# A change to a kernel

A Trainium2 kernel in Tile. Each change is traced through the code before it is run; then its result is given, and at the end why.

## The inputs

The reference program's inputs, by name, type and shape:

~~~text
x: float32 [4, 512, 512]
ctx_1024: float32 [4, 512, 256]
mask_BxS2_bf1: bool [4, 512]
L0_attn_Wq_w: float32 [512, 512]
L0_attn_Wq_b: float32 [512]
L0_attn_Wk_w: float32 [32, 512]
L0_attn_Wk_b: float32 [32]
L0_attn_Wv_w: float32 [32, 512]
L0_attn_Wv_b: float32 [32]
L0_xattn_Wq: float32 [128, 256]
L0_xattn_bq: float32 [128]
L0_xattn_Wk: float32 [128, 256]
L0_xattn_bk: float32 [128]
L0_ffn_gate_up_packed: int32 [2816, 64]
L0_ffn_gate_up_scales: float16 [4, 2816]
L0_ffn_down_packed: int32 [512, 176]
L0_ffn_down_scales: float16 [11, 512]
L1_attn_Wqkv_w: float32 [1536, 512]
L1_attn_Wqkv_b: float32 [1536]
L1_attn_out_w: float32 [512, 512]
L1_attn_out_b: float32 [512]
L1_xattn_Wq: float32 [512, 2048]
L1_xattn_Wk: float32 [256, 1024]
L1_xattn_Wv: float32 [256, 1024]
L1_xattn_Wo: float32 [2048, 512]
L1_ffn_Wr: float32 [32, 512]
L1_ffn_U: float32 [32, 512, 16]
L1_ffn_V: float32 [32, 16, 512]
L1_ffn_attr: float32 [32, 32]
L1_ffn_Wa: float32 [1, 32]
~~~

## The kernel

This version passes the check below. Parts that the changes do not touch are left out, as marked.

~~~python
# ... lines 1 to 3 stand in the diff
import concourse.tile as tile
from concourse import mybir
from concourse.masks import make_identity
from concourse._compat import with_exitstack
F32 = mybir.dt.float32
F32R = mybir.dt.float32r
F16 = mybir.dt.float16
BF16 = mybir.dt.bfloat16
U16 = mybir.dt.uint16
# ... lines 13 to 16 left out
AX = mybir.AxisListType
P = 128
NB = 4
S = 512
D = 512
QT = S // P
KC = D // P
NH = 16
HD = 32
HG = P // HD
CD = 256
CC = CD // P
FI = 1408
NI = FI // P
XH = 128
NS = 32
R = 16
LN_EPS = 1e-5
RMS_EPS = 1e-6
BIG = 1e30
TBUFS = 57
WBUFS = 11
# ... lines 39 to 46 stand in the diff
    nc = tc.nc
    PSUM = bass.MemoryType.PSUM
    base = ctx.enter_context(tc.tile_pool(name="base", bufs=1))
    small = ctx.enter_context(tc.tile_pool(name="small", bufs=4))
# ... lines 51 to 57 stand in the diff
            nc.sync.dma_start(x[:, b * QT + t, :], a["x"][b, t * P : (t + 1) * P, :])
    cols = base.tile([P, 19], F32, name="cols")
    nc.scalar.dma_start(cols, a["cols"])
    mask8 = base.tile([P, NB * QT], U8, name="mask8")
    nc.scalar.dma_start(mask8, a["mask_col"])
    ident = base.tile([P, P], F32, name="ident")
    make_identity(nc, ident)
    identr = base.tile([P, P], F32R, name="identr")
    nc.vector.tensor_copy(identr, ident)
    ones = base.tile([P, HD], F32, name="ones")
    nc.gpsimd.memset(ones, 1.0)
    mhalf = base.tile([P, QT], F32, name="mhalf")
    nc.gpsimd.memset(mhalf, -0.5)
    shift = base.tile([P, 1], I32, name="shift")
    nc.gpsimd.iota(shift, pattern=[[0, 1]], base=0, channel_multiplier=1)
    nc.vector.tensor_scalar(shift, shift, 3, 2, ALU.bitwise_and, ALU.logical_shift_left)
    nc.vector.tensor_scalar(shift, shift, 12, None, ALU.bitwise_xor)
    desc_i = base.tile([P, NS], I32, name="desc_i")
    nc.gpsimd.iota(desc_i, pattern=[[-1, NS]], base=NS, channel_multiplier=0)
    desc = base.tile([P, NS], F32, name="desc")
    nc.vector.tensor_copy(desc, desc_i)
# ... lines 79 to 87 stand in the diff
        return tp_.tile(list(shape), dt, tag="t", name=name)
# ... lines 89 to 95 stand in the diff
                dst, lhsT=l, rhs=r, start=start and i == 0, stop=stop and i == len(pairs) - 1
            )
    def three(dst, pairs, start=True, stop=True):
        got = []
        for (lh, ll), (rh, rl) in pairs:
            got += [(lh, rh), (lh, rl), (ll, rh)]
# ... lines 102 to 141 stand in the diff
    def chunks(w):
        return w.rearrange("(c p) o -> p c o", p=P)
    def layernorm_T(t0, t1, b, before=None):
        st = {"hT": [None] * KC, "h": [None] * QT}
        def stats(t):
            if t == 0:
                st["mv"] = small.tile([P, QT, 2], F32, name="mv")
            s6 = small.tile([P, 6], F32, name="s6")
            nc.vector.bn_stats(s6, x[:, b * QT + t, :])
            nc.vector.bn_aggr(st["mv"][:, t, :], s6)
        def rstd():
            var = small.tile([P, QT], F32, name="var")
            nc.vector.tensor_scalar(var, st["mv"][:, :, 1], LN_EPS, None, ALU.add)
            st["rstd"] = small.tile([P, QT], F32, name="rstd")
            inv_sqrt(st["rstd"], var)
        def norm(t):
            h = st["h"][t] = T(name="h")
            nc.vector.tensor_scalar(
                h,
                x[:, b * QT + t, :],
                st["mv"][:, t, 0:1],
                st["rstd"][:, t : t + 1],
                ALU.subtract,
                ALU.mult,
            )
        def turn(c):
            tp = psum("pj")
            for t in range(QT):
# ... lines 170 to 178 stand in the diff
        cT = []
        def load(c):
# ... lines 181 to 187 stand in the diff
    def project(t0, t1, w, hT, n, done, tag="pj"):
        def whole():
            p = psum(tag)
# ... lines 191 to 207 stand in the diff
            sc = psum("sc")
# ... lines 209 to 229 stand in the diff
            nc.tensor.matmul(
                st,
                lhsT=keys(h)[0 : M0 + 2, tok(k)],
                rhs=u["qs"][h][0 : M0 + 2, :],
                start=True,
# ... lines 235 to 246 stand in the diff
            for h in range(HG):
                nc.tensor.matmul(
                    u["po"][h * HD : (h + 1) * HD, :],
                    lhsT=values(h, k),
                    rhs=u["pT"][k, h],
# ... lines 252 to 348 stand in the diff
            o = slice(j * FI + i * P, j * FI + (i + 1) * P)
            for c in range(KC):
                nc.sync.dma_start(
                    w[:, c * P : (c + 1) * P],
                    a["gu_packed"][c * HD : (c + 1) * HD, o]
                    .unsqueeze(1)
                    .to_broadcast([HD, 4, P]),
                )
            nc.sync.dma_start(
                sc.rearrange("p (c o) -> p c o", c=KC),
                a["gu_scales"][:, o].unsqueeze(0).to_broadcast([P, KC, P]),
            )
        else:
            nc.sync.dma_start(
                w,
# ... lines 364 to 387 stand in the diff
        t0 = now + b * per
        cT = context(t0 - 1.7 * per, b)
        u = {"qk": [None] * 2, "at": [None] * QT, "aT": [None] * QT}
        def both(pq, j, u=u):
            u["qk"][j] = pair(name="qk")
            split(u["qk"][j], pq, cols[:, 5 + j : 6 + j])
        for j in range(2):
            project(
                t0 - (1.35 - 0.15 * j) * per,
                t0 - (1.2 - 0.15 * j) * per,
                lambda k, j=j: wx(slice(k * 2 * P + j * P, k * 2 * P + (j + 1) * P)),
                cT,
                CC,
                lambda pq, j=j, both=both: both(pq, j),
            )
        def energies(t, u=u):
            sc = psum("sc")
            three(sc, [(at(u["qk"][0], ALL, tok(t)), at(u["qk"][1]))])
            nm = small.tile([P, 1], F32, name="nmx")
            nc.vector.tensor_reduce(nm, sc, AX.X, ALU.max, negate=True)
            e = u["at"][t] = T(name="at")
            den = small.tile([P, 1], F32, name="den")
            nc.scalar.activation(e, sc, AF.Exp, bias=nm, accum_out=den)
            rec = small.tile([P, 1], F32, name="rec")
            nc.vector.reciprocal(rec, den)
            nc.vector.tensor_scalar(e, e, rec, None, ALU.mult)
        def turn(k, u=u):
            tp = psum("st")
            for t in range(QT):
                nc.tensor.transpose(tp[:, tok(t)], u["at"][t][:, k * P : (k + 1) * P], ident)
            u["aT"][k] = pair(name="aT")
            split(u["aT"][k], tp)
        put(t0 - 0.9 * per, t0 - 0.5 * per, [lambda t=t, f=energies: f(t) for t in range(QT)])
# ... lines 421 to 427 stand in the diff
    now += NB * per
    per = PER_FF
    for b in range(NB):
        tb = now + b * (NI * per + GAP_FF)
        hT = layernorm_T(tb - 14, tb - 2, b)
        v = {}
        def inner(i, ws, hT=hT):
            st = {}
            def silu(pg):
                st["g"] = T(name="sg")
                nc.scalar.activation(st["g"], pg, AF.Silu, scale=4.0)
            def times(pu):
# ... lines 440 to 453 stand in the diff
            project(
                t0,
                t0 + per / 2,
                lambda k, w=ws[0]: w(slice(k * P, (k + 1) * P)),
                hT,
                KC,
                silu,
                tag="sc",
            )
            project(
                t0 + per / 2,
                t0 + per,
                lambda k, w=ws[1]: w(slice(k * P, (k + 1) * P)),
                hT,
                KC,
                times,
                tag="pj",
# ... lines 471 to 477 stand in the diff
            ss = small.tile([P, QT], F32, name="ss")
            for t in range(QT):
                sq = T(name="sq")
                nc.scalar.activation(sq, y[t], AF.Square, accum_out=ss[:, t : t + 1])
            ms = small.tile([P, QT], F32, name="ms")
            nc.vector.tensor_scalar(ms, ss, 1.0 / D, RMS_EPS / 256, ALU.mult, ALU.add)
            rr = small.tile([P, QT], F32, name="rr")
            inv_sqrt(rr, ms)
# ... lines 486 to 493 stand in the diff
    bias_row = {}
    def load_bias():
        bias_row["t"] = T(name="outb")
# ... lines 497 to 504 stand in the diff
        put(tb + 0.1 * per, tb + 2 * per, [lambda t=t, f=add_bias: f(t) for t in range(QT)])
        wv = [
            weight(
                tb + (0.9 + 0.1 * c) * per,
                ("v1", c),
                a["wqkv1"][c * P : (c + 1) * P, 2 * D : 3 * D],
                keep=True,
            )
            for c in range(KC)
        ]
        v = {}
        def values(k, v=v, hT=hT, wv=wv):
            pv = psum("pj")
            three(pv, [(at(hT[c], ALL, tok(k)), wv[c]()) for c in range(KC)])
            v[k] = T(name="v")
            nc.scalar.copy(v[k], pv)
        put(tb + 1.35 * per, tb + 2.0 * per, [lambda k=k, f=values: f(k) for k in range(QT)])
        oT = []
        for c in range(KC):
            t0 = now + (4 * b + c) * per
            u = {}
# ... lines 526 to 532 stand in the diff
                    keep=True,
                )
# ... lines 535 to 565 stand in the diff
                u,
# ... lines 567 to 572 stand in the diff
            weight(te - 12 + c, ("o1", c), a["wout1"][c * P : (c + 1) * P, :], keep=True)
            for c in range(KC)
        ]
        def project_out(t, b=b, oT=oT, wo=wo):
            po = psum("pj")
            three(po, [(at(oT[c], ALL, tok(t)), wo[c]()) for c in range(KC)])
            add_to_x(b * QT + t, po)
        put(te, te + 0.7 * per, [lambda t=t, f=project_out: f(t) for t in range(QT)])
    now += 16 * per
    per = PER_X1
    now += GAP_X1
    for b in range(NB):
        tb = now + NH * b * per
        cT = context(tb - 3.2 * per, b)
        hT = layernorm_T(tb - 1.9 * per, tb - 1.1 * per, b)
        mk = {}
        def mask_row(b=b, mk=mk):
            m8 = T(U8, name="m8")
            nc.sync.dma_start(m8, a["mask_row"][b : b + 1, :].to_broadcast([P, S]))
            mk["b"] = T(name="mb")
            nc.vector.tensor_scalar(mk["b"], m8, -1.0, BIG, ALU.add, ALU.mult)
        put(tb - 2 * per, tb - 2 * per, [mask_row])
        for g in range(4):
            tg = tb + 4 * g * per
            kv = {"k": [None] * 2, "v": [None] * 2}
            wk = weight(
                tg - 3.2 * per,
                ("xk", g),
                chunks(a["xwk1"][:, 2 * g * XH : 2 * (g + 1) * XH]),
                CC,
                keep=True,
            )
            wv = weight(
                tg - 2.6 * per,
                ("xv", g),
                chunks(a["xwv1"][:, 2 * g * XH : 2 * (g + 1) * XH]),
                CC,
                keep=True,
            )
            def keyed(pk, j, kv=kv):
                kv["k"][j] = pair(name="kT")
                split(kv["k"][j], pk)
            for j in range(2):
                project(
                    tg - (1.9 - 0.3 * j) * per,
                    tg - (1.6 - 0.3 * j) * per,
                    lambda k, j=j, wk=wk: wk(slice(k * 2 * XH + j * XH, k * 2 * XH + (j + 1) * XH)),
                    cT,
                    CC,
                    lambda pk, j=j, f=keyed: f(pk, j),
                )
            def values(k, kv=kv, cT=cT, wv=wv, b=b):
# ... lines 625 to 639 left out
            oT = []
            for i in range(4):
                h = 4 * g + i
                t0 = tg + i * per
                wq = weight(
# ... lines 645 to 648 left out
                    keep=True,
# ... lines 650 to 662 left out
                def score(t, u=u, kv=kv, i=i, mk=mk):
                    sc = psum("sc")
                    three(sc, [(at(u["q"], ALL, tok(t)), at(kv["k"][i // 2]))])
                    pe = u["pe"][t] = T(name="pe")
                    nm = small.tile([P, 1], F32, name="nmc", bufs=6)
# ... lines 668 to 670 left out
                    nms = small.tile([P, 1], F32, name="nmsc", bufs=6)
# ... lines 672 to 677 left out
                def scale(t, u=u):
# ... lines 679 to 682 left out
                def turn(k, u=u):
                    tp = psum("st")
                    for t in range(QT):
                        nc.tensor.transpose(
                            tp[:, tok(t)], u["pe"][t][:, k * P : (k + 1) * P], ident
                        )
                    u["pT"][k] = pair(name="pT")
                    split(u["pT"][k], tp)
                def weigh(k, u=u, kv=kv, i=i, oT=oT):
                    if k == 0:
                        u["po"] = psum("acc")
                    n0 = (i // 2) * XH
                    three(
                        u["po"],
                        [(at(kv["v"][k // 2], ALL, k % 2, slice(n0, n0 + XH)), at(u["pT"][k]))],
# ... lines 698 to 700 left out
                    if k == QT - 1:
                        o = pair(name="o")
                        split(o, u["po"])
                        oT.append(o)
                put(t0, t0 + per, [lambda t=t, f=score: f(t) for t in range(QT)])
                put(
                    t0 + 0.15 * per, t0 + 1.15 * per, [lambda t=t, f=scale: f(t) for t in range(QT)]
                )
                put(t0 + 1.25 * per, t0 + 1.75 * per, [lambda k=k, f=turn: f(k) for k in range(QT)])
                put(t0 + 1.6 * per, t0 + 2.2 * per, [lambda k=k, f=weigh: f(k) for k in range(QT)])
            te = tg + 5.5 * per
            wo = [
                weight(
# ... lines 714 to 716 left out
                    keep=True,
# ... lines 718 to 720 left out
            def project_out(t, b=b, oT=oT, wo=wo):
                po = psum("pj")
                three(po, [(at(oT[i], ALL, tok(t)), wo[i]()) for i in range(4)])
                add_to_x(b * QT + t, po)
            put(te, te + 2 * per, [lambda t=t, f=project_out: f(t) for t in range(QT)])
    now += NB * NH * per
    per = PER_R1
    now += GAP_R1
    r1 = {}
    def prepare():
        at_ = small.tile([P, NS * 32 + 32], F32, name="at_", bufs=1)
        nc.sync.dma_start(at_, a["attr"].to_broadcast([P, NS * 32 + 32]))
        at3 = at_[:, 0 : NS * 32].rearrange("p (s e) -> p s e", s=NS)
        nc.vector.tensor_tensor(
            at3, at3, at_[:, NS * 32 :].unsqueeze(1).to_broadcast([P, NS, 32]), ALU.mult
        )
        az = small.tile([P, NS], F32, name="az", bufs=1)
        nc.vector.tensor_reduce(az, at3, AX.X, ALU.add)
        r1["aw"] = small.tile([P, NS], F32, name="aw", bufs=1)
        nc.scalar.activation(r1["aw"], az, AF.Sigmoid)
        wrs = small.tile([P, KC, NS], F32, name="wrs", bufs=1)
        nc.sync.dma_start(wrs, chunks(a["wr1"]))
# ... lines 743 to 749 stand in the diff
    ]
    wrv = [
        weight(now - 6 + 2 * c, ("rv1", c), a["wrv1"][c * P : (c + 1) * P, :]) for c in range(KC)
    ]
    def wide(t1):
        return t1.unsqueeze(2).to_broadcast([P, QT, NS])
    def along(t1):
        return t1.unsqueeze(1).to_broadcast([P, QT, NS])
    def slots(name):
        return small.tile([P, QT, NS], F32, name=name, bufs=2)
# ... lines 760 to 762 left out
    def reduced(src, op):
        dst = small.tile([P, QT], F32, tag="red", name="red", bufs=8)
        nc.vector.tensor_reduce(dst, src, AX.X, op)
        return dst
    def first_max(src, m, name):
        e = tt(slots(name), src, wide(m), ALU.is_equal)
        tt(e, e, along(desc), ALU.mult)
        return tt(e, e, wide(reduced(e, ALU.max)), ALU.is_equal)
    for b in range(NB):
        t0 = now + b * per
        hT = layernorm_T(t0 - 2.1 * per, t0 - 1.5 * per, b)
        u = {"gu": [None] * QT, "gT": [None] * KC}
        def scores(p, u=u):
            u["scT"] = T(name="scT")
            nc.scalar.copy(u["scT"][0:NS, :], p[0:NS, :])
        def route_part(k, u=u, hT=hT, scores=scores):
            if k == 0:
                u["pst"] = psum("sc")
            three(u["pst"][0:NS, :], [(at(r1["wr"], ALL, k), at(hT[k]))], k == 0, k == KC - 1)
            if k == KC - 1:
                scores(u["pst"])
        put(t0 - 1.45 * per, t0 - 1.2 * per, [lambda k=k, f=route_part: f(k) for k in range(KC)])
        def gates(u=u):
            psc = psum("sc")[:, 0 : QT * NS].rearrange("p (t s) -> p t s", t=QT)
            for t in range(QT):
                nc.tensor.transpose(psc[:, t, :], u["scT"][0:NS, tok(t)], ident[0:NS, 0:NS])
            sc = slots("scn")
            nc.vector.tensor_copy(sc, psc)
            m1 = small.tile([P, QT], F32, name="m1")
            nc.vector.tensor_reduce(m1, sc, AX.X, ALU.max)
            o1 = first_max(sc, m1, "o1")
            rest = slots("rest")
            nc.vector.scalar_tensor_tensor(rest, o1, -3e38, sc, ALU.mult, ALU.add)
            o2 = first_max(rest, reduced(rest, ALU.max), "o2")
            tt(o1, o1, o2, ALU.add)
            e = tt(slots("e"), sc, wide(m1), ALU.subtract)
            nc.scalar.activation(e, e, AF.Exp)
            z = reduced(e, ALU.add)
            nc.vector.reciprocal(z, z)
            tt(e, e, wide(z), ALU.mult)
            tt(e, e, o1, ALU.mult)
            gs = reduced(e, ALU.add)
            nc.vector.tensor_scalar(gs, gs, 1e-8, None, ALU.add)
            nc.vector.reciprocal(gs, gs)
            tt(e, e, wide(gs), ALU.mult)
            gt = small.tile([P, QT], F32, name="gt")
            nc.vector.tensor_reduce(gt, tt(rest, e, along(r1["aw"]), ALU.mult), AX.X, ALU.add)
            nc.vector.tensor_scalar(gt, gt, 0.2, 0.9, ALU.mult, ALU.add)
# ... lines 811 to 817 stand in the diff
                gu.rearrange("p (s r) -> p s r", s=NS),
                pu.rearrange("p (s r) -> p s r", s=NS),
                u["e"][:, t, :].unsqueeze(2).to_broadcast([P, NS, R]),
                ALU.mult,
            )
        def turn(c, u=u):
            tp = psum("st")
            for t in range(QT):
                nc.tensor.transpose(tp[:, tok(t)], u["gu"][t][:, c * P : (c + 1) * P], ident)
            u["gT"][c] = pair(name="gT")
            split(u["gT"][c], tp)
        def outer(t, u=u, b=b):
            po = psum("pj")
            three(po, [(at(u["gT"][c], ALL, tok(t)), wrv[c]()) for c in range(KC)])
            res = T(name="res")
            nc.vector.scalar_tensor_tensor(
                res, po, u["gt"][:, t : t + 1], x[:, b * QT + t, :], ALU.mult, ALU.add
            )
            nc.sync.dma_start(out[b, t * P : (t + 1) * P, :], res)
# ... lines 837 to 843 stand in the diff
    def column(v):
        return np.asarray(v).reshape(-1, P).T
    def halves(v):
        return np.ascontiguousarray(v).view(np.uint16)
    i = {k: np.asarray(v) for k, v in i.items()}
# ... lines 849 to 851 left out
    got = {
        "x": i["x"],
        "ctxT": i["ctx_1024"].reshape(NB * S, CD).T,
        "mask_row": mask,
        "mask_col": mask.reshape(NB * QT, P).T,
        "cols": np.concatenate(
# ... lines 858 to 867 left out
        "wq0": i["L0_attn_Wq_w"].T,
        "wkv0": np.concatenate([kw, kw, kw, i["L0_attn_Wv_w"].T], axis=1),
# ... lines 870 to 885 left out
    return {k: np.ascontiguousarray(v) for k, v in got.items()}
def kernel(**inputs):
    import concourse.bacc as bacc
    from concourse.bass_utils import run_bass_kernel_spmd as run
    arrays = _layout(inputs)
    nc = bacc.Bacc("TRN2", target_bir_lowering=False, num_devices=1)
    args = {
        k: nc.dram_tensor(f"in_{k}", v.shape, mybir.dt.from_np(v.dtype), kind="ExternalInput").ap()
# ... lines 894 to 900 left out
~~~

## The check

Each version is built for the chip and then run in the instruction-level simulator with its race detector on. The run must end, and the outputs must be finite and agree with the reference within bounds. A version can fail by a data race, a semaphore race, a deadlock, NaN or inf, wrong values, a read of memory that it has not written, or a refusal by the build. The simulator fills memory that was never written with NaN and refuses most reads of bytes that still belong to an earlier tile. Tile gives a tile its slot at its first write; tiles of one tag take their slots in the order in which the code first writes them, while other ready work may be reordered; a deadlock over slots is found when the kernel is built.

## Change 1, to the kernel above

~~~diff
--- before.py
+++ after.py
@@ -1,3 +1,4 @@
+import heapq
 import math
 from contextlib import ExitStack
 import concourse.bass as bass
@@ -39,8 +40,15 @@
 START = 45.0
 PER_L0, PER_X0, PER_FF, PER_L1, PER_X1, PER_R1 = 16.5, 19.5, 7.8, 22.5, 13.5, 25.0
 GAP_FF, GAP_L1, GAP_X1, GAP_R1 = 2.0, 14.0, 20.0, 50.0
+A0, A1 = 2.8, 2.2
+BL0, BL1 = (2.0, 1.0), (1.5, 0.6)
+ADD0, ADD1 = 1, 0
+BANKS = {"pj": 2, "sc": 3, "st": 2, "acc": 1}
+Y = "acc", "st", "st", "sc"
+LN0, LN1 = 1.5, 1.5
+SUMS = 6.5
 LEAD_FF = 8.0
-DQ0 = 21
+LEAD_DQ = 18.0
 M0 = 96
 @with_exitstack
 def decoder_kernel(ctx: ExitStack, tc: tile.TileContext, a: dict, out: bass.AP):
@@ -51,7 +59,7 @@
     wp = ctx.enter_context(tc.tile_pool(name="weights", bufs=WBUFS))
     tp_ = ctx.enter_context(tc.tile_pool(name="tiles", bufs=TBUFS))
     dram = ctx.enter_context(tc.tile_pool(name="scratch", bufs=1, space=bass.MemoryType.DRAM))
-    ps = ctx.enter_context(tc.tile_pool(name="ps", bufs=2, space=PSUM))
+    ps = ctx.enter_context(tc.tile_pool(name="ps", bufs=1, space=PSUM))
     x = base.tile([P, NB * QT, D], F32, name="x")
     for b in range(NB):
         for t in range(QT):
@@ -79,9 +87,13 @@
     maskf = base.tile([P, NB * QT], F32, name="maskf")
     nc.vector.tensor_copy(maskf, mask8)
     plan = []
+    clock = {"now": 0.0, "n": 0}
     def put(t0, t1, fns):
         for j, fn in enumerate(fns):
-            plan.append((t0 + (t1 - t0) * (j + 0.5) / len(fns), len(plan), fn))
+            clock["n"] += 1
+            heapq.heappush(plan, (t0 + (t1 - t0) * (j + 0.5) / len(fns), clock["n"], fn))
+    def after(dt, fn):
+        put(clock["now"] + dt, clock["now"] + dt, [fn])
     def f32(t):
         return t.bitcast(F32)
     def T(dt=F32, shape=(P, S), name="t"):
@@ -89,7 +101,7 @@
     def pair(shape=(P, S), name="p"):
         return T(F32R, shape, name + "h"), T(F32R, shape, name + "l")
     def psum(tag):
-        return ps.tile([P, S], F32, tag=tag, name=tag)
+        return ps.tile([P, S], F32, tag=tag, name=tag, bufs=BANKS[tag])
     def mm(dst, pairs, start=True, stop=True):
         for i, (l, r) in enumerate(pairs):
             nc.tensor.matmul(
@@ -102,40 +114,54 @@
         mm(dst, got, start, stop)
     def at(pr, *ix):
         return pr[0][ix], pr[1][ix]
-    def split(pr, src, bias=None):
+    def split(pr, src, bias=None, dt=0.3):
         hi, lo = pr
-        if bias is None:
-            nc.scalar.copy(hi, src)
-            nc.vector.tensor_tensor(lo, src, f32(hi), ALU.subtract)
-        else:
-            nc.scalar.activation(hi, src, AF.Identity, bias=bias)
-            nc.vector.scalar_tensor_tensor(lo, src, bias, f32(hi), ALU.add, ALU.subtract)
-    def split_sbuf(pr, src):
+        def high():
+            if bias is None:
+                nc.scalar.copy(hi, src)
+            else:
+                nc.scalar.activation(hi, src, AF.Identity, bias=bias)
+        def low():
+            if bias is None:
+                nc.vector.tensor_tensor(lo, src, f32(hi), ALU.subtract)
+            else:
+                nc.vector.scalar_tensor_tensor(lo, src, bias, f32(hi), ALU.add, ALU.subtract)
+        after(dt, high)
+        after(dt + 0.7, low)
+    def split_sbuf(pr, src, dt):
         hi, lo = pr
-        nc.vector.tensor_copy(hi, src)
-        nc.gpsimd.tensor_tensor(lo, src, f32(hi), ALU.subtract)
+        after(dt, lambda: nc.vector.tensor_copy(hi, src))
+        after(dt + 0.8, lambda: nc.gpsimd.tensor_tensor(lo, src, f32(hi), ALU.subtract))
     def inv_sqrt(dst, src):
         nc.gpsimd.tensor_tensor(dst, src, mhalf, ALU.pow)
     def add_to_x(t, src):
         nc.vector.tensor_tensor(x[:, t, :], x[:, t, :], src, ALU.add)
     tok = lambda t: slice(t * P, (t + 1) * P)
     ALL = slice(None)
-    stored = {}
+    stored, early = {}, []
+    def split_weight(key, src, cols, keep=True):
+        w = wp.tile([P, 2, S], F32R, tag="w", name="w")
+        st = T(name="ws")
+        nc.sync.dma_start(st if cols is None else st.rearrange("p (c o) -> p c o", c=cols), src)
+        split_sbuf((w[:, 0, :], w[:, 1, :]), st, 3.5)
+        if keep:
+            stored[key] = dram.tile([P, 2, S], F32R, name=f"scr_{len(stored)}")
+            after(8, lambda: nc.sync.dma_start(f32(stored[key]), f32(w)))
+        return w
     def weight(t, key, src, cols=None, keep=False):
         got = {}
         def load():
-            w = wp.tile([P, 2, S], F32R, tag="w", name="w")
-            got["w"] = w
             if key in stored:
-                nc.sync.dma_start(f32(w), f32(stored[key]))
-                return
-            st = T(name="ws")
-            nc.sync.dma_start(st if cols is None else st.rearrange("p (c o) -> p c o", c=cols), src)
-            split_sbuf((w[:, 0, :], w[:, 1, :]), st)
-            if keep:
-                stored[key] = dram.tile([P, 2, S], F32R, name=f"scr_{len(stored)}")
-                nc.sync.dma_start(f32(stored[key]), f32(w))
+                got["w"] = wp.tile([P, 2, S], F32R, tag="w", name="w")
+                nc.sync.dma_start(f32(got["w"]), f32(stored[key]))
+            elif key[0] == "ff":
+                got["w"] = wp.tile([P, 2, S], F32R, tag="w", name="w")
+                dequant(key[1], key[2], got["w"])
+            else:
+                got["w"] = split_weight(key, src, cols, keep)
         put(t, t, [load])
+        if keep:
+            early.append((key, src, cols))
         def parts(sl=ALL):
             return got["w"][:, 0, sl], got["w"][:, 1, sl]
         return parts
@@ -170,9 +196,10 @@
                 nc.tensor.transpose(tp[:, tok(t)], st["h"][t][:, c * P : (c + 1) * P], ident)
             st["hT"][c] = pair(name="hT")
             split(st["hT"][c], tp)
-        m, n = t0 + (t1 - t0) * 0.4, t0 + (t1 - t0) * 0.6
-        put(t0, m, [lambda t=t: stats(t) for t in range(QT)] + [rstd])
-        put(m, n, [lambda t=t: norm(t) for t in range(QT)])
+        m, n = t0 + (t1 - t0) * 0.45, t0 + (t1 - t0) * 0.7
+        put(t0, m, [lambda t=t: stats(t) for t in range(QT)])
+        put(m, m, [rstd])
+        put(m + 0.1, n, [lambda t=t: norm(t) for t in range(QT)])
         put(n, t1, [lambda c=c: turn(c) for c in range(KC)])
         return st["hT"]
     def context(t, b):
@@ -181,7 +208,7 @@
             st = T(name="cst")
             nc.sync.dma_start(st, a["ctxT"][c * P : (c + 1) * P, b * S : (b + 1) * S])
             pr = pair(name="cT")
-            split_sbuf(pr, st)
+            split_sbuf(pr, st, 3.5)
             cT.append(pr)
         put(t, t + 1, [lambda c=c: load(c) for c in range(CC)])
         return cT
@@ -191,17 +218,21 @@
             three(p, [(w(k), at(hT[k])) for k in range(n)])
             done(p)
         put(t0, t1, [whole])
-    def stacks(pr, order):
-        got = []
-        for h in range(HG):
-            st = T(F32R, name="stack")
-            for i, j in enumerate(order):
-                nc.sync.dma_start(
-                    f32(st)[i * HD : (i + 1) * HD, :], f32(pr[j])[h * HD : (h + 1) * HD, :]
-                )
-            got.append(st)
+    def stacks(pr, order, dt):
+        got = [T(F32R, name="stack") for _ in range(HG)]
+        def move(h, i, j):
+            nc.sync.dma_start(
+                f32(got[h])[i * HD : (i + 1) * HD, :], f32(pr[j])[h * HD : (h + 1) * HD, :]
+            )
+        n = 0
+        for part in range(2):
+            for h in range(HG):
+                for i, j in enumerate(order):
+                    if j == part:
+                        after(dt + 1.0 * part + 0.15 * n, lambda a=(h, i, j): move(*a))
+                        n += 1
         return got
-    def group(t0, per, u, keys, values, done):
+    def group(t0, per, u, keys, values, done, on_dve, lead):
         def score(h, t):
             if h == 0 and t == 0:
                 u["nm"] = small.tile([P, QT, HG], F32, name="nm")
@@ -209,21 +240,35 @@
             nc.tensor.matmul(
                 sc, lhsT=u["qs"][h][0:M0, tok(t)], rhs=keys(h)[0:M0, :], start=True, stop=True
             )
-            nc.vector.tensor_reduce(u["nm"][:, t, h : h + 1], sc, AX.X, ALU.max, negate=True)
+            after(
+                0.3,
+                lambda: nc.vector.tensor_reduce(
+                    u["nm"][:, t, h : h + 1], sc, AX.X, ALU.max, negate=True
+                ),
+            )
         def maxima():
             nm = u["nm"]
             nms = small.tile([P, QT, HG, 2], F32R, name="nms")
             nc.vector.tensor_copy(nms[:, :, :, 0], nm)
             nc.vector.tensor_tensor(nms[:, :, :, 1], nm, f32(nms)[:, :, :, 0], ALU.subtract)
-            tp = ps.tile([P, S], F32R, tag="pj", name="pjm")
-            for t in range(QT):
-                nc.tensor.transpose(
-                    tp[0 : 2 * HG, tok(t)], nms[:, t, :, :].rearrange("p h j -> p (h j)"), identr
-                )
-            mT = T(F32R, name="mT")
-            nc.scalar.copy(mT[0 : 2 * HG, :], f32(tp)[0 : 2 * HG, :])
-            for h in range(HG):
-                nc.sync.dma_start(f32(u["qs"][h])[M0 : M0 + 2, :], f32(mT)[2 * h : 2 * h + 2, :])
+            def turn():
+                tp = ps.tile([P, S], F32R, tag="pj", name="pjm", bufs=BANKS["pj"])
+                for t in range(QT):
+                    nc.tensor.transpose(
+                        tp[0 : 2 * HG, tok(t)],
+                        nms[:, t, :, :].rearrange("p h j -> p (h j)"),
+                        identr,
+                    )
+                mT = T(F32R, name="mT")
+                after(0.3, lambda: nc.scalar.copy(mT[0 : 2 * HG, :], f32(tp)[0 : 2 * HG, :]))
+                for h in range(HG):
+                    after(
+                        0.9,
+                        lambda h=h: nc.sync.dma_start(
+                            f32(u["qs"][h])[M0 : M0 + 2, :], f32(mT)[2 * h : 2 * h + 2, :]
+                        ),
+                    )
+            after(1.2, turn)
         u["pT"], u["acc"] = {}, [None] * HG
         def exps(k, h):
             st = psum("st")
@@ -235,12 +280,17 @@
                 stop=True,
             )
             pT = u["pT"][k, h] = T(name="pT")
-            nc.scalar.activation(pT, st, AF.Exp, scale=1.0 / math.sqrt(HD))
-            if k == 1:
-                u["acc"][h] = T(name="acc")
-                nc.gpsimd.tensor_tensor(u["acc"][h], u["pT"][0, h], pT, ALU.add)
-            elif k > 1:
-                nc.gpsimd.tensor_tensor(u["acc"][h], u["acc"][h], pT, ALU.add)
+            after(
+                0.3, lambda: nc.scalar.activation(pT, st, AF.Exp, scale=1.0 / math.sqrt(HD))
+            )
+            def add():
+                if k == 1:
+                    u["acc"][h] = T(name="acc")
+                first = u["pT"][0, h] if k == 1 else u["acc"][h]
+                eng = nc.vector if k == QT - 1 and h < on_dve else nc.gpsimd
+                eng.tensor_tensor(u["acc"][h], first, pT, ALU.add)
+            if 0 < k < QT - 1 or k and on_dve >= 0:
+                after(1.0, add)
         def weigh(k):
             if k == 0:
                 u["po"] = psum("acc")
@@ -252,97 +302,118 @@
                     start=(k == 0),
                     stop=(k == QT - 1),
                 )
+            if k == QT - 1:
+                u["oT"] = T(name="oT")
+                after(0.9, lambda: nc.scalar.copy(u["oT"], u["po"]))
         def sums():
             pd = psum("pj")
-            for h in range(HG):
-                nc.tensor.matmul(
-                    pd[h * HD : (h + 1) * HD, :], lhsT=ones, rhs=u["acc"][h], start=True, stop=True
-                )
-            done(u["po"], pd)
+            rows = [u["acc"]] + [[u["pT"][QT - 1, h] for h in range(HG)]] * (on_dve < 0)
+            for n, row in enumerate(rows):
+                for h in range(HG):
+                    nc.tensor.matmul(
+                        pd[h * HD : (h + 1) * HD, :],
+                        lhsT=ones,
+                        rhs=row[h],
+                        start=n == 0,
+                        stop=n == len(rows) - 1,
+                    )
+            done(u["oT"], pd)
         put(
-            t0 - 1.3 * per,
-            t0 - 0.35 * per,
+            t0 - lead[0] * per,
+            t0 - lead[1] * per,
             [lambda h=h, t=t: score(h, t) for h in range(HG) for t in range(QT)],
         )
-        put(t0 - 0.34 * per, t0 - 0.34 * per, [maxima])
+        put(t0 - lead[1] * per + 1, t0 - lead[1] * per + 1, [maxima])
         put(t0, t0 + per, [lambda k=k, h=h: exps(k, h) for k in range(QT) for h in range(HG)])
         for k in range(QT):
             e = t0 + per * (4 * k + 5.5) / 16
             put(e, e, [lambda k=k: weigh(k)])
-        e = t0 + per + 6.5
+        e = t0 + per + SUMS
         put(e, e, [sums])
     now = START
     per = PER_L0
     wq0 = [weight(-9 + c, ("q0", c), a["wq0"][c * P : (c + 1) * P, :]) for c in range(KC)]
     wkv = weight(-10, "kv0", chunks(a["wkv0"]), KC)
     for b in range(NB):
-        tb = now + 4 * b * per - 2.4 * per
-        hT = layernorm_T(tb - 0.75 * per, tb - 0.25 * per, b)
+        tb = now + 4 * b * per - (A0 + 0.25) * per
+        hT = layernorm_T(tb - (0.25 + LN0) * per, tb - 0.25 * per, b)
         kv = {}
-        def keys_values(pk, kv=kv):
-            ks = kv["ks"] = T(F32R, name="ks")
-            nc.gpsimd.memset(f32(ks)[M0:P, :], 1.0)
-            nc.scalar.activation(ks[0:M0, :], pk[0:M0, :], AF.Identity, bias=cols[0:M0, 4:5])
-            r = slice(HD, 2 * HD)
-            nc.vector.scalar_tensor_tensor(
-                ks[r, :], pk[r, :], cols[r, 4:5], f32(ks)[r, :], ALU.add, ALU.subtract
-            )
-            kv["vT"] = T(name="vT")
-            nc.scalar.activation(
-                kv["vT"][M0:P, :], pk[M0:P, :], AF.Identity, bias=cols[M0:P, 4:5]
-            )
         def turn_values(kv=kv):
             pv = psum("pj")[:, 0 : QT * HD].rearrange("p (k e) -> p k e", k=QT)
             for k in range(QT):
                 nc.tensor.transpose(pv[:, k, :], kv["vT"][M0:P, tok(k)], ident[M0:P, M0:P])
             kv["v"] = small.tile([P, QT, HD], F32, name="v", bufs=2)
             nc.vector.tensor_copy(kv["v"], pv)
+        def keys_values(pk, kv=kv, turn_values=turn_values):
+            ks = kv["ks"] = T(F32R, name="ks")
+            nc.gpsimd.memset(f32(ks)[M0:P, :], 1.0)
+            nc.scalar.activation(ks[0:M0, :], pk[0:M0, :], AF.Identity, bias=cols[0:M0, 4:5])
+            r = slice(HD, 2 * HD)
+            after(
+                0.8,
+                lambda: nc.vector.scalar_tensor_tensor(
+                    ks[r, :], pk[r, :], cols[r, 4:5], f32(ks)[r, :], ALU.add, ALU.subtract
+                ),
+            )
+            kv["vT"] = T(name="vT")
+            nc.scalar.activation(
+                kv["vT"][M0:P, :], pk[M0:P, :], AF.Identity, bias=cols[M0:P, 4:5]
+            )
+            after(2.5, turn_values)
         project(tb - 0.25 * per, tb, lambda k: wkv(slice(k * P, (k + 1) * P)), hT, KC, keys_values)
-        put(tb + 0.5 * per, tb + 0.5 * per, [turn_values])
         for c in range(KC):
             t0 = now + (4 * b + c) * per
             u = {}
             def queries(pq, u=u, c=c):
                 q = pair(name="q")
-                split(q, pq, cols[:, c : c + 1])
-                u["qs"] = stacks(q, (0, 0, 1))
+                split(q, pq, cols[:, c : c + 1], 2.5)
+                u["qs"] = stacks(q, (0, 0, 1), 3.6)
             project(
-                t0 - 2.4 * per,
-                t0 - 1.9 * per,
+                t0 - (A0 + 0.1) * per,
+                t0 - (A0 - 0.1) * per,
                 lambda k, c=c: wq0[k](slice(c * P, (c + 1) * P)),
                 hT,
                 KC,
                 queries,
             )
-            def turn_back(po, pd, b=b, c=c, u=u, t0=t0):
-                u["oT"], u["dT"] = T(name="oT"), T(name="dT")
-                nc.scalar.copy(u["oT"], po)
-                nc.scalar.copy(u["dT"], pd)
-            def finish(b=b, c=c, u=u):
-                pdn = psum("pj").rearrange("p (t e) -> p t e", t=QT)
-                for t in range(QT):
-                    nc.tensor.transpose(pdn[:, t, :], u["dT"][:, tok(t)], ident)
+            def turn_back(oT, pd, b=b, c=c):
+                dT = T(name="dT")
+                after(1.0, lambda: nc.scalar.copy(dT, pd))
                 rd = small.tile([P, QT, HG], F32, name="rd")
-                nc.vector.reciprocal(rd, pdn.rearrange("p t (h e) -> p t h e", h=HG)[:, :, :, 0])
-                pon = psum("pj").rearrange("p (t e) -> p t e", t=QT)
-                for t in range(QT):
-                    nc.tensor.transpose(pon[:, t, :], u["oT"][:, tok(t)], ident)
-                on = T(shape=(P, QT, P), name="on")
-                for t in range(QT):
-                    nc.vector.tensor_tensor(
-                        on[:, t, :].rearrange("p (h e) -> p h e", h=HG),
-                        pon[:, t, :].rearrange("p (h e) -> p h e", h=HG),
-                        rd[:, t, :].unsqueeze(2).to_broadcast([P, HG, HD]),
-                        ALU.mult,
-                    )
-                xc = x[:, b * QT : (b + 1) * QT, c * P : (c + 1) * P]
-                nc.gpsimd.tensor_tensor(xc, xc, on, ALU.add)
+                def sums_back():
+                    pdn = psum("pj")
+                    for t in range(QT):
+                        nc.tensor.transpose(pdn[:, tok(t)], dT[:, tok(t)], ident)
+                    ds = pdn.rearrange("p (t h e) -> p t h e", t=QT, h=HG)[:, :, :, 0]
+                    after(0.5, lambda: nc.vector.reciprocal(rd, ds))
+                def weighted_back():
+                    pon = psum("pj")
+                    for t in range(QT):
+                        nc.tensor.transpose(pon[:, tok(t)], oT[:, tok(t)], ident)
+                    on = T(name="on")
+                    def over():
+                        nc.vector.tensor_tensor(
+                            on.rearrange("p (g e) -> p g e", e=HD),
+                            pon.rearrange("p (g e) -> p g e", e=HD),
+                            rd.rearrange("p t h -> p (t h)")
+                            .unsqueeze(2)
+                            .to_broadcast([P, QT * HG, HD]),
+                            ALU.mult,
+                        )
+                    def add():
+                        xc = x[:, b * QT : (b + 1) * QT, c * P : (c + 1) * P]
+                        nc.gpsimd.tensor_tensor(
+                            xc, xc, on.rearrange("p (t e) -> p t e", t=QT), ALU.add
+                        )
+                    after(0.8, over)
+                    after(1.8, add)
+                after(2.5, sums_back)
+                after(3.2, weighted_back)
             group(
-                t0, per, u, lambda h, kv=kv: kv["ks"], lambda h, k, kv=kv: kv["v"][:, k, :], turn_back
-            )
-            put(t0 + per + 9, t0 + per + 9, [finish])
-    l0_start, now = now, now + 16 * per
-    def dequant(i, j):
+                t0, per, u, lambda h, kv=kv: kv["ks"], lambda h, k, kv=kv: kv["v"][:, k, :], turn_back, ADD0, BL0
+            )
+    now += 16 * per
+    def dequant(i, j, r):
         w = T(U16, name="dw")
         sc = T(F16, name="dsc")
         if j < 2:
@@ -364,24 +435,28 @@
                 a["dn_packed"][i * HD : (i + 1) * HD, :].unsqueeze(1).to_broadcast([HD, 4, D]),
             )
             nc.sync.dma_start(sc, a["dn_scales"][i : i + 1, :].to_broadcast([P, D]))
-        nc.vector.tensor_scalar(w, w, shift, 0xF000, ALU.logical_shift_left, ALU.bitwise_and)
-        f = T(U16, name="df")
-        nc.vector.tensor_scalar(f, w, 6, 0x3E00, ALU.logical_shift_right, ALU.bitwise_or)
-        g = T(BF16, name="dg")
-        nc.vector.tensor_scalar(g, f.bitcast(BF16), 0.25, -0.25, ALU.min, ALU.add)
-        nc.vector.tensor_tensor(g, f.bitcast(BF16), g, ALU.add)
-        nc.vector.tensor_scalar(w, w, 0x8000, None, ALU.bitwise_and)
-        nc.vector.tensor_tensor(w, w, g.bitcast(U16), ALU.bitwise_or)
-        v = T(name="dv")
-        nc.vector.tensor_tensor(v, w.bitcast(BF16), sc, ALU.mult)
-        r = wp.tile([P, 2, S], F32R, tag="w", name="w")
-        nc.scalar.copy(r[:, 0, :], v)
-        nc.gpsimd.tensor_tensor(r[:, 1, :], v, f32(r)[:, 0, :], ALU.subtract)
+        f, g, v = T(U16, name="df"), T(BF16, name="dg"), T(name="dv")
+        fb = f.bitcast(BF16)
         stored["ff", i, j] = dram.tile([P, 2, S], F32R, name=f"ff_{i}_{j}")
-        nc.sync.dma_start(f32(stored["ff", i, j]), f32(r))
-    todo = [(i, j) for i in range(NI) for j in range(3)]
-    put(l0_start, now - 1.5 * per, [lambda i=i, j=j: dequant(i, j) for i, j in todo[:DQ0]])
-    put(now - 1.5 * per, now + 150, [lambda i=i, j=j: dequant(i, j) for i, j in todo[DQ0:]])
+        dve = nc.vector
+        steps = [
+            lambda: dve.tensor_scalar(
+                w, w, shift, 0xF000, ALU.logical_shift_left, ALU.bitwise_and
+            ),
+            lambda: dve.tensor_scalar(f, w, 6, 0x3E00, ALU.logical_shift_right, ALU.bitwise_or),
+            lambda: dve.tensor_scalar(g, fb, 0.25, -0.25, ALU.min, ALU.add),
+            lambda: dve.tensor_tensor(g, fb, g, ALU.add),
+            lambda: dve.tensor_scalar(w, w, 0x8000, None, ALU.bitwise_and),
+            lambda: dve.tensor_tensor(w, w, g.bitcast(U16), ALU.bitwise_or),
+            lambda: dve.tensor_tensor(v, w.bitcast(BF16), sc, ALU.mult),
+        ]
+        for n, step in enumerate(steps):
+            after(5 + 0.9 * n, step)
+        after(12, lambda: nc.scalar.copy(r[:, 0, :], v))
+        after(
+            13, lambda: nc.gpsimd.tensor_tensor(r[:, 1, :], v, f32(r)[:, 0, :], ALU.subtract)
+        )
+        after(17, lambda: nc.sync.dma_start(f32(stored["ff", i, j]), f32(r)))
     per = PER_X0
     wx = weight(now - 1.9 * per, "x0", chunks(a["wx0"]), CC)
     for b in range(NB):
@@ -421,7 +496,7 @@
         put(t0 - 0.25 * per, t0 + 0.05 * per, [lambda k=k, f=turn: f(k) for k in range(QT)])
         hT = layernorm_T(t0 - 0.6 * per, t0 - 0.1 * per, b)
         def mix(t, u=u, b=b, hT=hT):
-            po = psum("acc")
+            po = psum(("acc", "st")[t % 2])
             three(po, [(at(hT[c], ALL, tok(t)), at(u["aT"][c])) for c in range(KC)])
             add_to_x(b * QT + t, po)
         put(t0 + 0.2 * per, t0 + 0.95 * per, [lambda t=t, f=mix: f(t) for t in range(QT)])
@@ -440,14 +515,18 @@
                 hm = T(name="hm")
                 nc.vector.tensor_tensor(hm, st["g"], pu, ALU.mult)
                 hs = st["hs"] = pair(name="hs")
-                nc.scalar.copy(hs[0], hm)
-                nc.gpsimd.tensor_tensor(hs[1], hm, f32(hs[0]), ALU.subtract)
+                after(1.0, lambda: nc.scalar.copy(hs[0], hm))
+                after(
+                    1.6, lambda: nc.gpsimd.tensor_tensor(hs[1], hm, f32(hs[0]), ALU.subtract)
+                )
             return st, silu, times
         y = {}
         for i in range(NI):
             t0 = tb + i * per
             ws = [
-                weight(t0 + (0, 0.5, 1.6)[j] * per - LEAD_FF, ("ff", i, j), None)
+                weight(
+                    t0 + (0, 0.5, 1.6)[j] * per - (LEAD_FF if b else LEAD_DQ), ("ff", i, j), None
+                )
                 for j in range(3)
             ]
             st, silu, times = inner(i, ws)
@@ -471,7 +550,7 @@
             )
             def outer(t, i=i, st=st, w=ws[2], y=y):
                 if i == 0:
-                    y[t] = psum(("acc", "st")[t % 2])
+                    y[t] = psum(Y[t])
                 three(y[t], [(at(st["hs"], ALL, tok(t)), w())], i == 0, i == NI - 1)
             put(t0 + 1.6 * per, t0 + 2.6 * per, [lambda t=t, f=outer: f(t) for t in range(QT)])
         def finish(b=b, y=y):
@@ -486,8 +565,9 @@
             for t in range(QT):
                 xt = x[:, b * QT + t, :]
                 nc.vector.scalar_tensor_tensor(xt, y[t], rr[:, t : t + 1], xt, ALU.mult, ALU.add)
-        e = tb + NI * per + 1.61 * per
-        put(e, e, [finish])
+        f = tb + NI * per + 1.61 * per
+        put(f, f, [finish])
+    ff_rest = now + NI * per, now + NB * (NI * per + GAP_FF) - 40
     now += NB * (NI * per + GAP_FF)
     per = PER_L1
     now += GAP_L1
@@ -497,8 +577,8 @@
         nc.sync.dma_start(bias_row["t"], a["outb"].to_broadcast([P, D]))
     put(now - 3.2 * per, now - 3.2 * per, [load_bias])
     for b in range(NB):
-        tb = now + 4 * b * per - 2.4 * per
-        hT = layernorm_T(tb - 0.55 * per, tb, b)
+        tb = now + 4 * b * per - (A1 + 0.2) * per
+        hT = layernorm_T(tb - LN1 * per, tb, b)
         def add_bias(t, b=b):
             xt = x[:, b * QT + t, :]
             nc.gpsimd.tensor_tensor(xt, xt, bias_row["t"], ALU.add)
@@ -526,7 +606,7 @@
             for j in range(2):
                 n0 = j * D + c * P
                 w = weight(
-                    t0 - (2.7 - 0.2 * j) * per,
+                    t0 - (A1 + 0.5 - 0.2 * j) * per,
                     ("qk1", j, c),
                     chunks(a["wqkv1"][:, n0 : n0 + P]),
                     KC,
@@ -535,31 +615,33 @@
                 def turned(pq, j=j, c=c, u=u):
                     q = pair(name="q")
                     n = 7 + 4 * j + c
-                    split(q, pq, cols[:, n : n + 1])
+                    split(q, pq, cols[:, n : n + 1], 2.5)
                     if j == 0:
-                        u["qs"] = stacks(q, (0, 0, 1))
+                        u["qs"] = stacks(q, (0, 0, 1), 3.6)
                         return
-                    u["ks"] = stacks(q, (0, 1, 0))
+                    u["ks"] = stacks(q, (0, 1, 0), 3.6)
                     for h in range(HG):
                         nc.gpsimd.memset(f32(u["ks"][h])[M0:P, :], 1.0)
                 project(
-                    t0 - (2.3 - 0.3 * j) * per,
-                    t0 - (2.0 - 0.3 * j) * per,
+                    t0 - (A1 + 0.1 - 0.3 * j) * per,
+                    t0 - (A1 - 0.1 - 0.3 * j) * per,
                     lambda k, w=w: w(slice(k * P, (k + 1) * P)),
                     hT,
                     KC,
                     turned,
                 )
-            def normalise(po, pd, c=c, oT=oT):
+            def normalise(w, pd, c=c, oT=oT):
                 rd = T(name="rdT")
-                nc.vector.reciprocal(rd, pd)
                 on = T(name="on")
-                nc.vector.tensor_tensor(on, po, rd, ALU.mult)
                 o = pair(name="o")
                 bc = cols[:, 15 + c : 16 + c]
-                nc.scalar.activation(o[0], on, AF.Identity, bias=bc)
-                nc.vector.scalar_tensor_tensor(o[1], on, bc, f32(o[0]), ALU.add, ALU.subtract)
                 oT.append(o)
+                for q in range(4):
+                    after(
+                        1.2 + 0.9 * q, lambda q=q: nc.vector.reciprocal(rd[:, tok(q)], pd[:, tok(q)])
+                    )
+                after(5.0, lambda: nc.vector.tensor_tensor(on, w, rd, ALU.mult))
+                split(o, on, bc, 5.8)
             group(
                 t0,
                 per,
@@ -567,6 +649,8 @@
                 lambda h, u=u: u["ks"][h],
                 lambda h, k, v=v, c=c: v[k][:, (4 * c + h) * HD : (4 * c + h + 1) * HD],
                 normalise,
+                ADD1,
+                BL1,
             )
         te = now + 4 * (b + 1) * per + 15
         wo = [
@@ -743,7 +827,7 @@
         wr = r1["wr"] = tuple(
             small.tile([P, KC, NS], F32R, name=f"wr{j}", bufs=1) for j in range(2)
         )
-        split_sbuf(wr, wrs)
+        split_sbuf(wr, wrs, 3.5)
     put(now - 60, now - 60, [prepare])
     wu = [
         weight(now - 16 + 2 * c, ("u1", c), a["wu1"][c * P : (c + 1) * P, :]) for c in range(KC)
@@ -811,7 +895,7 @@
             u["e"], u["gt"] = e, gt
         put(t0 - 1.0 * per, t0 - 1.0 * per, [gates])
         def inner(t, u=u, hT=hT):
-            pu = psum("acc")
+            pu = psum(("acc", "st")[t % 2])
             three(pu, [(at(hT[c], ALL, tok(t)), wu[c]()) for c in range(KC)])
             gu = u["gu"][t] = T(name="gu")
             nc.vector.tensor_tensor(
@@ -837,7 +921,16 @@
         put(t0, t0 + 0.8 * per, [lambda t=t, f=inner: f(t) for t in range(QT)])
         put(t0 + 0.95 * per, t0 + 1.2 * per, [lambda c=c, f=turn: f(c) for c in range(KC)])
         put(t0 + 1.3 * per, t0 + 2.0 * per, [lambda t=t, f=outer: f(t) for t in range(QT)])
-    for _, _, fn in sorted(plan, key=lambda e: e[:2]):
+    first = {}
+    for key, src, c in early:
+        first.setdefault(key, (src, c))
+    put(
+        ff_rest[0],
+        ff_rest[1],
+        [lambda k=k, s=s, c=c: split_weight(k, s, c) for k, (s, c) in first.items()],
+    )
+    while plan:
+        clock["now"], _, fn = heapq.heappop(plan)
         fn()
 def _layout(i):
     import numpy as np
~~~

### Trace

1. Hunks in the diff's order.
   - Imports `heapq`.
   - Adds constants (`A0`, `A1`, `BL0`, `BL1`, `ADD0`, `ADD1`, `BANKS`, `Y`, `LN0`, `LN1`, `SUMS`, `LEAD_DQ`) and drops `DQ0`.
   - PSUM pool goes to bufs=1, with per-tag counts from `BANKS`.
   - `plan` becomes a heap; `clock` and `after` are added.
   - `psum` takes `bufs=BANKS[tag]`.
   - `split` and `split_sbuf` defer their hi and lo writes. `split_weight` is new, `weight` loads through it or `dequant`, and `early` collects keep-weights.
   - `layernorm_T` gets new fractions; `context` splits 3.5 later.
   - `stacks`, `group`, `maxima`, `exps`, `weigh` and `sums` are deferred, touching tags "t", "pj", "st", "acc", "sc".
   - L0: `tb` and the layernorm, key/value, query and finish timings move.
   - `dequant` writes a given `r` in deferred steps.
   - X0 `mix` and R1 `inner` alternate PSUM tags; FF `y` takes its tags from `Y`.
   - FF: `hs` is deferred, the leads change, `ff_rest` is added.
   - L1: timings and `normalise` are deferred. `prepare` splits 3.5 later.
   - The tail schedules `early` and drains the heap.

2. PSUM space. `BANKS` gives 2+3+2+1 = 8 tiles of [128, 512] F32, 2 KiB each, one bank per tile. The Trainium skill's PSUM page gives 8 banks per partition, so the sum fits exactly. `pjm` is also tag "pj" with the same count. Space closes.

3. The heap. The last lines pop the smallest (time, n) and set `clock["now"]` to that event's planned time; `after(dt, fn)` pushes at that time plus dt. The code order seen by Tile is therefore the order of planned times. The counter `n` is unique, so functions are never compared. Consequence: Tile derives dependencies from code order, so a deferred write planned later than its reader's event is emitted after that reader. Each deferred producer has to be compared with its first consumer.

4. Layernorm for L0, b=0. `now = 45`, `per = 16.5`. `tb = 45 - (2.8 + 0.25) * 16.5 = 45 - 50.325 = -5.325`. The layernorm runs from tb - 1.75*16.5 = -34.2 to tb - 4.125 = -9.45, a span of 24.75. `m` = -23.06, `n` = -16.875. The statistics end before m, `rstd` is at m, and the norms lie between m+0.1 and n. The four `turn` calls fall at about -15.95, -14.09, -12.23 and -10.38. `split` adds 0.3 and 1.0, so the last hi is at -10.08 and the last lo at -9.38. Is hT ready for the key/value projection? That is planned at the middle of `put(t0, t1, [whole])` with t0 = tb-0.25*per and t1 = tb: -5.325 - 2.0625 = -7.39. hT closes, with about 2.0 to spare.

5. The other operand of that projection is `wkv = weight(-10, "kv0", chunks(a["wkv0"]), KC)`. At -10 `load` runs. The key is not in `stored`, and `key[0]` is "k", so `got["w"] = split_weight(...)`. That makes `w`, DMAs the source into `st`, and calls `split_sbuf((w[:, 0, :], w[:, 1, :]), st, 3.5)`. The writes of `w` are `after(dt, ...)` for hi, at -10 + 3.5 = -6.5, and `after(dt + 0.8, ...)` for lo, at -5.7. No other line writes this `w`.

6. Question: does the projection at -7.39 come after -6.5? It does not: -7.39 < -6.5. When `whole` runs, `three(p, [(w(k), at(hT[k])) ...])` calls `wkv(slice(0, 128))`, whose `parts` returns `got["w"][:, 0, sl]` and `[:, 1, sl]`. The tile object exists, so Python raises no KeyError, but neither half has been written. The first matmul takes `lhsT = w[:, 0, 0:128]` with no earlier write to depend on. In the old kernel `load` wrote both halves in its own event, and its projection was planned at about 3.3 with tb = 45 - 39.6 = 5.4.

7. Could something move the two events? `START = 45.0`, the `PER_` line and the `wkv` line are unchanged context in the diff. A single function in `put` gets the factor (0+0.5)/1, so the midpoint is right. A heap tie is not involved. Tile can reorder ready work, but a write traced after a read becomes a write after that read, so no reordering turns the later copy into the matmul's producer. The suspicion stands on every schedule.

8. Neighbouring weights. `wq0[c]` loads at -9+c; c=3 is at -6, hi at -2.5 and lo at -1.7. The query projection for c=0 is at 45 - 2.8*16.5 = -1.2. This closes by 0.5. Only `wkv` is late.

9. Queries, stacks and scores in L0. The split is at +2.5 and +3.2 after -1.2. The stack moves start at 3.6, the lo part runs at 3.6 + 1.0 + 0.15*8 and later, and the last is at +6.25, or 5.05. Scores start after 45 - 33 = 12. Closes. In L1 keys are projected at t0 - 1.9*22.5 and scores start at t0 - 1.5*22.5, a distance of 9 against 6.25. Closes.

10. `maxima` and `sums`. The last L0 score is about 0.5 before t0 - per and its reduce 0.3 later, while `maxima` is 1 after t0 - per. The last `add` is near t0 + per + 0.5, the oT copy near t0 + per + 2.45, and `sums` at t0 + per + 6.5. Both close.

11. FF dequant at b=0. The j=0 load is at t0-18, hi at t0-6, lo at t0-5, used at t0+1.95. The j=1 load is at t0-14.1, lo at t0-1.1, used at t0+5.85. The j=2 load is at t0-5.52, lo at t0+7.48, used from t0+12.48. `hs` is complete at t0+5.85+1.6 and used at t0+12.48. All close.

12. FF banks. `y` holds acc, both st and one sc. `finish` is at tb + 85.8 + 12.56 = tb + 98.36; the next batch's first `outer` is at about tb + 101.26. After the last batch, `finish` is at FF start + 361.8 and L1's exps begin past 365.2. Closes.

13. `early` splits run from FF start + 85.8 to + 311.2 in first-use order. The first qk1 load is at 365.2 - 60.75 = 304.45, and its key is fifth in that order, stored long before. Closes.

14. Weighing. The one fault found is certain and very early: the L0 key/value matmul reads `wkv` at planned time -7.39, while its halves are first written at -6.5 and -5.7. That is a read of memory never written. Since Tile gives a slot only at the first write, the build might meet it as a refusal or an unsatisfiable slot instead, but by nature it is an unwritten read. The forecast is a failure by reading unwritten memory.

Verdict before the run: it reads memory that it has not written, or goes out of bounds (chance of passing: 4 in 100).

### Result

The version read memory that it had not written, or went out of bounds.

~~~text
RuntimeError: Attempt to read data for sbuf tensor w_174 (id: 36) accessed memory that's uninitialized
~~~

## Trying a fix

Step 6 found it: `w_174` is the SBUF tile named `w` in `split_weight`, here evidently `wkv`, whose halves come at -6.5 and -5.7, after the projection at -7.39. The number 174 and id 36 identify the tile, not a time; the load must precede -11.69.

~~~diff
--- before.py
+++ after.py
@@ -334,5 +334,5 @@
     per = PER_L0
     wq0 = [weight(-9 + c, ("q0", c), a["wq0"][c * P : (c + 1) * P, :]) for c in range(KC)]
-    wkv = weight(-10, "kv0", chunks(a["wkv0"]), KC)
+    wkv = weight(-13, "kv0", chunks(a["wkv0"]), KC)
     for b in range(NB):
         tb = now + 4 * b * per - (A0 + 0.25) * per
~~~

Loading at -13 puts the halves at -9.5 and -8.7, before the projection at -7.39. The weight still needs one of 11 slots, and the four `wq0` tiles follow, so the space count is unchanged. The recounted weights in L1, X0, FF and R1 precede their uses. What remains is a late split behind the left-out X1 lines, that the early failure hid. Chance of passing: 84 in 100.

The patched version passed the check.

The run confirms that the tile was `wkv`: the patch moves that one load, and with it its two copies, and nothing else, and the check passes; a chip was not tried. It cures the fault, since both halves are now traced before the projection. The change stays whole; the staging tile is claimed three units earlier. The forecast's doubt about the left-out X1 lines was a guess, and no fault appeared there. No other printed place needs mending.

## Why change 1 failed

The rule is Tile's: dependencies follow the traced order, and here `heapq.heappop` sets that order by planned time, so a copy traced after its reader cannot be the reader's producer. Before the change, `load` itself issued both copies, and the projection was planned near 3.34.

A chip would meet the fault too: the matmul would read whatever the SBUF held, corrupting batch 0's keys and values (not run).

The trace in hindsight. Steps 4 to 6 decided it, and they hold when recounted. Step 13's "first-use order" is loose: the early splits follow the order of the `weight` calls, so the four `v1` keys come first although the first `qk1` load (304.45) precedes the first `v1` load (331.45). That is why `qk1` is fifth, and the check still closes. Step 14 left open a refusal or a slot failure in the build; the message settles that as a read of uninitialized SBUF. The trace named no second fault, and the patched version showed none.

To carry over. When a change defers the writes of a tile to later planned events, compare the planned time of each deferred write with that of the first consumer, especially where the same change also moves that consumer earlier.
